# A change to a kernel

A Trainium2 kernel in raw Bass. Each change is traced through the code before it is run; then its result is given, and at the end why.

## The inputs

From the reference program:

~~~python
kernel_name = 'mk_sandwich_d2_jaxref_r8_4b14be'
~~~

The reference program's inputs, by name, type and shape:

~~~text
L0_attn_seq: float32 [2, 2048, 128]
L0_attn_norm_w: float32 [128]
L0_attn_w_qkv: float32 [128, 3072]
L0_attn_pm_k: float32 [16, 16, 64]
L0_attn_pm_v: float32 [16, 16, 64]
L0_attn_w_out: float32 [1024, 128]
L0_attn_b_out: float32 [128]
L0_ffn_g1: float32 [128]
L0_ffn_g2: float32 [128]
L0_ffn_Wq: float32 [128, 128]
L0_ffn_Wkc: float32 [32, 128]
L0_ffn_Wvc: float32 [32, 128]
L0_ffn_Wo: float32 [128, 128]
L0_ffn_Wr: float32 [8, 128]
L0_ffn_expert_bias: float32 [8]
L0_ffn_sW1: float32 [128, 128]
L0_ffn_sW2: float32 [128, 128]
L0_ffn_sW3: float32 [128, 128]
L0_ffn_eW1: float32 [8, 128, 128]
L0_ffn_eW2: float32 [8, 128, 128]
L0_ffn_eW3: float32 [8, 128, 128]
L1_attn_Wq: float32 [2, 128, 128]
L1_attn_Wk: float32 [128, 128]
L1_attn_Wv: float32 [128, 128]
L1_attn_Wo: float32 [128, 256]
L1_ffn_router_W: float32 [128, 8]
L1_ffn_router_b: float32 [8]
L1_ffn_ln_g: float32 [8, 128]
L1_ffn_ln_b: float32 [8, 128]
L1_ffn_W1: float32 [8, 128, 512]
L1_ffn_b1: float32 [8, 512]
L1_ffn_W2: float32 [8, 512, 128]
L1_ffn_b2: float32 [8, 128]
~~~

## The kernel

This version passes the check below. Parts that the changes do not touch are left out, as marked.

~~~python
import numpy as np
import concourse.bass as bass
import concourse.mybir as mybir
from contextlib import ExitStack
F32 = mybir.dt.float32
F32R = mybir.dt.float32r
BF16 = mybir.dt.bfloat16
U32 = mybir.dt.uint32
ALU = mybir.AluOpType
ACT = mybir.ActivationFunctionType
AXX = mybir.AxisListType.X
P = 128
# ... lines 13 to 17 left out
BLK = 512
BPT = BLK // P
NBLK = BATCH * SEQ // BLK
BB = SEQ // BLK
# ... lines 22 to 59 left out
FILL = [("pt", 0), ("pt", 1), ("ot", 0), ("pt", 2), ("pt", 3), ("ot", 1), ("pt", 4)]
# ... lines 61 to 67 left out
def local_attention(nc, dr, X, g):
    m = Mem(nc, "a_")
    with m:
# ... lines 71 to 196 left out
        pt = m.sb("pt", [P, H0 + 2, P])
# ... lines 198 to 219 left out
        exp_done = m.sem("exp_done")
# ... lines 221 to 261 left out
        with nc.Block() as block:
# ... lines 263 to 274 left out
            def _(dve):
# ... lines 276 to 302 left out
                def softmax_back(a, s):
                    T = a * ST + s
                    dve.wait_ge(exp_done, (T + 1) * H0)
# ... lines 306 to 413 left out
            def _(act):
# ... lines 415 to 417 left out
                def exps(a, s, j):
                    act.wait_ge(s_max, (a * ST + s) * QUADS + j + 1)
                    for k in range(8):
                        slot = 8 * j + k
                        nc.scalar.activation(e[:, s, slot, :], sbank[:, 2 * j + k // 4, k % 4 * KEYS0:(k % 4 + 1) * KEYS0],
                                             ACT.Exp, bias=mx[:, s, slot:slot + 1]).then_inc(exp_done, 1)
                def evacuate(a, s, *fills):
                    for i in fills:
# ... lines 426 to 428 left out
                        nh = 2 if (kind, q) == ("pt", 4) else 4
                        to = pt if kind == "pt" else ot
# ... lines 431 to 466 left out
            def _(pe):
# ... lines 468 to 496 left out
                def scores(b, s, j):
                    T = b * ST + s
                    if T > 0:
                        pe.wait_ge(exp_done, (T - 1) * H0 + 8 * j + 8)
# ... lines 501 to 517 left out
                def fill(a, s, *fills):
                    T = a * ST + s
                    for i in fills:
# ... lines 521 to 526 left out
                        if kind == "pt":
# ... lines 528 to 530 left out
                        else:
                            pe.wait_ge(fill_copied, T * FILLS + FILL.index(("pt", 2 * q + 1)) + 1)
                            if (s, q) == (0, 0):
                                pe.wait_ge(v_copied, (a + 1) * 2 * ST)
                            for pr in range(4 * q, 4 * q + 4):
                                for hh in range(2):
                                    h = 2 * pr + hh
                                    last = nc.tensor.matmul(
                                        bank[64 * hh:64 * hh + 64, (pr % 4) * P:(pr % 4 + 1) * P],
                                        v[:, a % 3, s, h * DH0:(h + 1) * DH0], pt[:, slot_of(h), :], start=True, stop=True)
                        last.then_inc(fill_mm, 1)
                def out_project(a, s):
# ... lines 543 to 549 left out
                    for i in range(2):
                        last = nc.tensor.matmul(bank[:, 0:D], pt[:, H0 + i, :], pmvw[:, i, :], start=False, stop=(i == 1))
# ... lines 552 to 579 left out
                    if older:
                        out_project(z, 1)
                    if nxt is not None:
                        turn(nxt)
                    if old:
                        scores(a, 1, 0)
                    if live:
                        project(b, 4)
                    if old:
                        scores(a, 1, 1)
                    if live:
                        project(b, 5)
                    if old:
                        fill(a, 0, 0)
                    if live:
                        project(b, 6)
                    if old:
                        fill(a, 0, 1)
                    if live:
                        project(b, 7)
                    if old:
                        fill(a, 0, 2, 3, 4)
                    if live:
                        scores(b, 0, 0)
                    if old:
                        fill(a, 0, 5, 6)
                        out_project(a, 0)
                    if live:
                        scores(b, 0, 1)
class Stats:
    CHUNKS = 4
    CT = TILES // CHUNKS
    def __init__(self, m, t, g):
        self.passed = g["passed_dve"]
        self.mean = m.sb("mean", [P, TILES, 2])
        self.rs = m.sb("rs", [P, 2, TILES])
        self.r, self.rr = self.rs[:, 0, :], self.rs[:, 1, :]
        self.half = m.sb("half", [P, TILES])
        self.ve = m.sb("ve", [P, 2, TILES])
        self.bst = t.sb("bst", [P, TILES, 6])
        self.vt = t.sb("vt", [P, TILES])
        self.step = t.sem("stat_step")
        self.powed = t.sem("stat_pow")
        self.chunk_steps = 2 * self.CT + 3
def stats_vector(nc, dve, X, S, eps2, mid=None, chunks=range(4)):
    if 0 in chunks:
        nc.vector.memset(S.half[:, :], -0.5).then_inc(S.step, 1)
    for c in chunks:
        at = 1 + c * S.chunk_steps
        tiles = slice(c * S.CT, (c + 1) * S.CT)
        for i in range(tiles.start, tiles.stop):
            nc.vector.bn_stats(S.bst[:, i, :], X[:, i, :]).then_inc(S.step, 1)
        for i in range(tiles.start, tiles.stop):
            dve.wait_ge(S.step, at + i - tiles.start + 1)
            nc.vector.bn_aggr(S.mean[:, i, :], S.bst[:, i, :]).then_inc(S.step, 1)
        dve.wait_ge(S.step, at + 2 * S.CT)
        nc.vector.tensor_scalar(S.vt[:, tiles], S.mean[:, tiles, 1], 1e-5, eps2, ALU.add, ALU.mult).then_inc(S.step, 1)
        nc.vector.tensor_scalar(S.ve[:, 0, tiles], S.mean[:, tiles, 1], 1e-5, None, ALU.add).then_inc(S.step, 1)
        dve.wait_ge(S.step, at + 2 * S.CT + 2)
        nc.vector.tensor_tensor(S.ve[:, 1, tiles], S.vt[:, tiles], S.mean[:, tiles, 1], ALU.add).then_inc(S.step, 1)
    if mid:
        mid()
def stats_pool(nc, pool, S, rows=slice(0, 2), chunks=range(4)):
    n = rows.stop - rows.start
    for c in chunks:
        tiles = slice(c * S.CT, (c + 1) * S.CT)
        pool.wait_ge(S.step, 1 + (c + 1) * S.chunk_steps)
        nc.gpsimd.tensor_tensor(S.rs[:, rows, tiles], S.ve[:, rows, tiles],
                                S.half[:, 0:n * S.CT].rearrange("p (a b) -> p a b", b=S.CT),
                                ALU.pow).then_inc(S.powed, 1)
HB = 4
DK = D // HB
QROWS = 3 * DK
SCALE_B = 1.0 / np.sqrt(np.float32(DK))
KT = SEQ // P
NCH = SEQ // BLK
NE = 8
UNITS = 2 * BB
P1 = 2 * BPT * NCH
RING = 6
# ... lines 660 to 668 stand in the diff
    with m:
        xn = m.sb("xn", [P, 2, BPT, D])
        xh = m.sb("xh", [P, SEQ], F32R)
        xl = m.sb("xl", [P, SEQ], F32R)
        ks = m.sb("ks", [QROWS + 2, SEQ], F32R)
        qs = [m.sb(f"qs{w}", [QROWS + 2, HB, UQ], F32R) for w in range(3)]
        vt = m.sb("vt", [P, 2, BLK])
        v1 = m.sb("v1", [P, KT, DK])
        ones = m.sb("ones", [P, DK])
        pt = m.sb("pt", [P, RING, HB, UQ])
        psum = m.sb("psum", [P, SUMS, HB, UQ])
        mxp = m.sb("mxp", [P, HB * UT, NCH])
        mt = m.sb("mt", [P, UT, HB * DK])
        ots = m.sb("ots", [P, 2, UQ])
        rd = m.sb("rd", [P, UT, HB])
        p1b = m.ps("p1b", 2)
        stb = m.ps("stb", 4)
        pvb = m.ps("pvb")
        misc = m.ps("misc")
        negm = misc[:, BLK - HB * UT:BLK].rearrange("p (h t) -> p h t", t=UT)
        r_done = m.sem("r_done")
        normed = m.sem("normed")
        zeroed = m.sem("zeroed")
        xn_ready = m.sem("xn_ready")
        xt_mm = m.sem("xt_mm")
        xh_ready = m.sem("xh_ready")
        xl_ready = m.sem("xl_ready")
        kv_mm = m.sem("kv_mm")
        k_hi = m.sem("k_hi")
        k_lo = m.sem("k_lo")
        vt_ready = m.sem("vt_ready")
        vt_mm = m.sem("vt_mm")
        v_ready = m.sem("v_ready")
        q_mm = m.sem("q_mm")
        q_hi = m.sem("q_hi")
        q_lo = m.sem("q_lo")
        p1_mm = m.sem("p1_mm")
        p1_max = m.sem("p1_max")
        m_neg = m.sem("m_neg")
        m_split = m.sem("m_split")
        mt_mm = m.sem("mt_mm")
        m_row0 = m.sem("m_row0")
        m_row1 = m.sem("m_row1")
        summed = m.sem("summed")
        den_mm = m.sem("den_mm")
        st_mm = m.sem("st_mm")
        exp_done = m.sem("exp_done")
        pv_mm = m.sem("pv_mm")
        den_last = m.sem("den_last")
        pv_evac = m.sem("pv_evac")
        post_mm = m.sem("post_mm")
        rd_done = m.sem("rd_done")
        post_done = m.sem("post_done")
        PAIRS_OF_TILES = KT // 2
        def pass_bank(r):
            return misc[:, :] if r % 3 == 2 else p1b[:, r % 3, :]
        def q_bank(hh):
            return p1b[:, hh, :]
# ... lines 727 to 733 stand in the diff
        LATE = {0: (2, 2), 1: (2, 2), 2: (2, 2), 3: (3, 3), 4: (2, 2)}
        ALL = {0: (3, 3), 1: (3, 3), 2: (3, 4), 3: (4, 3), 4: (3, 3)}
        TURN = 5
        def planned(table):
            return sum(sum(x) for x in table.values())
        def passes_at(u, g, half):
            if g >= TURN:
                return (u + 2, EARLY[g][half]) if u + 2 < UNITS else (None, 0)
            if u + 1 >= UNITS:
                return None, 0
            return u + 1, (ALL if u == 0 else LATE)[g][half]
        with nc.Block() as block:
            @block.vector
            def _(dve):
                def norm(b, i):
                    n = b * BB + i
                    if b > 0 and i == 0:
                        dve.wait_ge(S.powed, S.CHUNKS)
                    if i >= 2:
                        dve.wait_ge(xt_mm, n - 1)
                    for s in range(BPT):
                        tile = n * BPT + s
                        nc.vector.tensor_scalar(xn[:, i % 2, s, :], X[:, tile, :], S.mean[:, tile, 0:1],
                                                S.rr[:, tile:tile + 1], ALU.subtract, ALU.mult).then_inc(xn_ready, 1)
                def x_low(b, i):
                    dve.wait_ge(xh_ready, b * BB + i + 1)
                    cols = slice(i * BLK, (i + 1) * BLK)
                    nc.vector.tensor_tensor(xl[:, cols], stb[:, i, :], xh[:, cols].bitcast(F32),
                                            ALU.subtract).then_inc(xl_ready, 1)
                def kv_read(b, i):
                    n = b * BB + i
                    cols = slice(i * BLK, (i + 1) * BLK)
                    dve.wait_ge(kv_mm, n + 1)
                    if i >= 2:
                        dve.wait_ge(vt_mm, n - 1)
                    nc.vector.tensor_copy(vt[QROWS:P, i % 2, :], p1b[QROWS:P, i % 2, :]).then_inc(vt_ready, 1)
                    dve.wait_ge(k_hi, n + 1)
                    nc.vector.tensor_tensor(ks[DK:2 * DK, cols], p1b[DK:2 * DK, i % 2, :],
                                            ks[DK:2 * DK, cols].bitcast(F32), ALU.subtract).then_inc(k_lo, 1)
                def v_read(b, i):
                    dve.wait_ge(vt_mm, b * BB + i + 1)
                    nc.vector.tensor_copy(v1[:, i * BPT:(i + 1) * BPT, :],
                                          vbank(i)[:, 0:BPT * DK].rearrange("p (a b) -> p a b", b=DK)).then_inc(v_ready, 1)
                def load(b):
                    norm(b, 0)
                    norm(b, 1)
                    x_low(b, 0)
                    for i in range(BB):
                        if i + 2 < BB:
                            norm(b, i + 2)
                        if i + 1 < BB:
                            x_low(b, i + 1)
                        kv_read(b, i)
                        if i > 0:
                            v_read(b, i - 1)
                    v_read(b, BB - 1)
                def q_low(V):
                    for hp in range(2):
                        dst = qs[V % 3][2 * DK:3 * DK, 2 * hp:2 * hp + 2, :]
                        dve.wait_ge(q_hi, V * 2 + hp + 1)
                        nc.vector.tensor_tensor(dst, q_bank(hp)[2 * DK:3 * DK, :].rearrange("p (h q) -> p h q", h=2),
                                                dst.bitcast(F32), ALU.subtract).then_inc(q_lo, 1)
                def maxima(V, first, end):
                    for r in range(first, end):
                        dve.wait_ge(p1_mm, V * P1 + r + 1)
                        nc.vector.tensor_reduce(mxp[:, r // NCH, r % NCH:r % NCH + 1], pass_bank(r), AXX,
                                                ALU.max).then_inc(p1_max, 1)
                def top(V):
                    dve.wait_ge(p1_max, V * P1 + P1)
                    nc.vector.tensor_reduce(misc[:, BLK - HB * UT:BLK], mxp[:, :, :], AXX, ALU.max,
                                            negate=True).then_inc(m_neg, 1)
                    dve.wait_ge(m_neg, V + 1)
                    nt = negm.rearrange("p h t -> p t h")
                    hi, lo = mt[:, :, 0:HB * DK:DK], mt[:, :, 1:HB * DK:DK]
                    nc.vector.tensor_copy(hi.bitcast(F32R), nt).then_inc(m_split, 1)
                    dve.wait_ge(m_split, V * 2 + 1)
                    nc.vector.tensor_tensor(lo.bitcast(F32R), nt, hi, ALU.subtract).then_inc(m_split, 1)
                def max_row(V):
                    dve.wait_ge(mt_mm, V + 1)
                    for h in (0, 1):
                        nc.vector.tensor_copy(qs[V % 3][QROWS:QROWS + 2, h, :], misc[h * DK:h * DK + 2, 0:UQ]).then_inc(m_row0, 1)
                def post(U):
                    b, n = U // UNITS, block_of(U)
# ... lines 817 to 824 left out
                NORMS = UNITS - 3
# ... lines 826 to 843 left out
                for b in range(BATCH):
                    load(b)
                    V = b * UNITS
# ... lines 847 to 852 left out
                    for u in range(UNITS):
                        U = b * UNITS + u
                        if u > 0:
                            begun = planned(EARLY)
                            if u + 1 < UNITS:
# ... lines 858 to 862 left out
                        if u + 1 < UNITS:
                            maxima(U + 1, begun, P1)
                            top(U + 1)
                        if u + 2 < UNITS:
                            q_low(U + 2)
                        if u + 1 < UNITS:
                            max_row(U + 1)
                        if u + 2 < UNITS:
                            maxima(U + 2, 0, planned(EARLY))
                        between(b, u)
                    post(U)
            @block.scalar
            def _(act):
                def x_high(b, i):
                    act.wait_ge(xt_mm, b * BB + i + 1)
                    nc.scalar.activation(xh[:, i * BLK:(i + 1) * BLK], stb[:, i, :], ACT.Copy).then_inc(xh_ready, 1)
                def load(b):
                    x_high(b, 0)
                    x_high(b, 1)
                    for i in range(BB):
                        if i + 2 < BB:
                            x_high(b, i + 2)
                        n = b * BB + i
                        act.wait_ge(kv_mm, n + 1)
                        act.wait_ge(vt_ready, n + 1)
                        nc.scalar.activation(ks[0:QROWS, i * BLK:(i + 1) * BLK], p1b[0:QROWS, i % 2, :],
                                             ACT.Copy).then_inc(k_hi, 1)
                def q_high(V):
                    for hp in range(2):
                        act.wait_ge(q_mm, V * 2 + hp + 1)
                        nc.scalar.activation(qs[V % 3][0:QROWS, 2 * hp:2 * hp + 2, :],
                                             q_bank(hp)[0:QROWS, :].rearrange("p (h q) -> p h q", h=2),
                                             ACT.Copy).then_inc(q_hi, 1)
                def max_row(V):
                    act.wait_ge(mt_mm, V + 1)
                    for h in (2, 3):
                        nc.scalar.activation(qs[V % 3][QROWS:QROWS + 2, h, :], misc[h * DK:h * DK + 2, 0:UQ],
                                             ACT.Copy).then_inc(m_row1, 1)
                def evacuate(U):
                    act.wait_ge(den_last, U + 1)
                    if U > 0:
                        act.wait_ge(post_mm, U)
                    nc.scalar.activation(ots[:, :, :], pvb[:, :].rearrange("p (k q) -> p k q", k=2), ACT.Copy).then_inc(pv_evac, 1)
                for b in range(BATCH):
                    load(b)
                    q_high(b * UNITS)
                    max_row(b * UNITS)
                    q_high(b * UNITS + 1)
                    for u in range(UNITS):
                        U = b * UNITS + u
                        if u > 0:
                            evacuate(U - 1)
                        for i in range(KT):
                            T = U * KT + i
                            act.wait_ge(st_mm, T + 1)
                            if T >= RING:
                                act.wait_ge(pv_mm, T - RING + 1)
                                act.wait_ge(summed, sums_with(T - RING))
                            nc.scalar.activation(pt[:, T % RING, :, :].rearrange("p (b h) q -> p b (h q)", b=2),
                                                 stb[:, 2 * (i % 2):2 * (i % 2) + 2, :], ACT.Exp,
                                                 scale=float(SCALE_B)).then_inc(exp_done, 1)
                            if i == 3 and U in (2, 3):
                                later.high2(nc, act, U - 2)
                            if i == 3 and U == 4:
                                later.high(nc, act, 0)
                            if i == 3 and 4 <= U < 8:
                                later.high(nc, act, U - 3)
                            if i == 2 * TURN and u + 2 < UNITS:
                                q_high(U + 2)
                            if i == 2 * TURN + 1 and u + 1 < UNITS:
                                max_row(U + 1)
                    evacuate(U)
            @block.gpsimd
            def _(pool):
                nc.gpsimd.memset(ones[:, :], 1.0).then_inc(zeroed, 1)
                nc.gpsimd.memset(mt[:, :, :], 0.0).then_inc(zeroed, 1)
                pool.wait_ge(zeroed, 2)
                nc.gpsimd.memset(ks[QROWS:QROWS + 2, :].bitcast(F32), 1.0).then_inc(zeroed, 1)
                pool.wait_ge(zeroed, 3)
                def between(U):
                    if U in (2, 3):
                        stats_pool(nc, pool, S, rows=slice(1, 2), chunks=(U,))
                    if U in (4, 5):
                        half = slice(BT * (U - 4), BT * (U - 3))
                        pool.wait_ge(S.step, 1 + S.CHUNKS * S.chunk_steps)
                        nc.gpsimd.tensor_tensor(S.r[:, half], S.ve[:, 0, half], S.half[:, half], ALU.pow).then_inc(r_done, 1)
                    if U in (6, 7):
# ... lines 950 to 969 stand in the diff
                pe.wait_ge(zeroed, 3)
                def turn_in(b, i):
                    for s in range(BPT):
                        pe.wait_ge(xn_ready, (b * BB + i) * BPT + s + 1)
                        last = nc.tensor.transpose(stb[:, i, s * P:(s + 1) * P], xn[:, i % 2, s, :], ident[:, :])
                    last.then_inc(xt_mm, 1)
                def turn_values(b, i):
                    n = b * BB + i
                    if i >= 2:
                        pe.wait_ge(v_ready, n - 1)
                    pe.wait_ge(vt_ready, n + 1)
                    for s in range(BPT):
                        last = nc.tensor.transpose(vbank(i)[:, s * DK:(s + 1) * DK], vt[QROWS:P, i % 2, s * P:(s + 1) * P],
                                                   ident[QROWS:P, QROWS:P])
                    last.then_inc(vt_mm, 1)
                def load(b):
                    turn_in(b, 0)
                    turn_in(b, 1)
                    for i in range(BB):
                        n = b * BB + i
                        cols = slice(i * BLK, (i + 1) * BLK)
                        if i + 2 < BB:
                            turn_in(b, i + 2)
                        pe.wait_ge(xh_ready, n + 1)
                        pe.wait_ge(xl_ready, n + 1)
                        if i >= 2:
                            pe.wait_ge(k_lo, n - 1)
                        matmul_split(nc, p1b[:, i % 2, :], wkv[0][:, :], wkv[1][:, :], xh[:, cols],
                                     xl[:, cols]).then_inc(kv_mm, 1)
                        if i > 0:
                            turn_values(b, i - 1)
                    turn_values(b, BB - 1)
                    pe.wait_ge(k_lo, (b + 1) * BB)
                    pe.wait_ge(v_ready, (b + 1) * BB)
                def project(V):
                    n = block_of(V)
                    cols = slice(n * UQ, (n + 1) * UQ)
                    if V > 0:
                        pe.wait_ge(p1_max, V * P1)
                    for hp in range(2):
                        for hh in range(2):
                            h = 2 * hp + hh
                            last = matmul_split(nc, q_bank(hp)[0:QROWS, hh * UQ:(hh + 1) * UQ], wq[0][:, h, :], wq[1][:, h, :],
                                                xh[:, cols], xl[:, cols])
                        last.then_inc(q_mm, 1)
                def first_pass(V, r):
                    if r == 0:
                        pe.wait_ge(q_lo, V * 2 + 2)
                    if r == 2 and V > 0:
                        pe.wait_ge(m_row0, 2 * V)
                        pe.wait_ge(m_row1, 2 * V)
                    if r >= 3:
                        pe.wait_ge(p1_max, V * P1 + r - 2)
                    h, t, c = r // (UT * NCH), (r // NCH) % UT, r % NCH
                    nc.tensor.matmul(pass_bank(r), qs[V % 3][0:QROWS, h, t * P:(t + 1) * P],
                                     ks[0:QROWS, c * BLK:(c + 1) * BLK], start=True, stop=True).then_inc(p1_mm, 1)
                def max_rows(V):
                    pe.wait_ge(m_split, V * 2 + 2)
                    for t in range(UT):
                        last = nc.tensor.transpose(misc[:, t * P:(t + 1) * P], mt[:, t, :], ident[:, :])
                    last.then_inc(mt_mm, 1)
                def scores(U, i):
                    if i == 0:
                        pe.wait_ge(m_row0, 2 * U + 2)
                        pe.wait_ge(m_row1, 2 * U + 2)
                    if U * KT + i >= 2:
                        pe.wait_ge(exp_done, U * KT + i - 1)
                    for hp in range(2):
                        last = nc.tensor.matmul(stb[:, 2 * (i % 2) + hp, :], ks[:, i * P:(i + 1) * P],
                                                qs[U % 3][:, 2 * hp:2 * hp + 2, :].rearrange("p h q -> p (h q)"),
                                                start=True, stop=True)
                    last.then_inc(st_mm, 1)
                def values(U, i):
                    T = U * KT + i
                    if i == 0 and U > 0:
                        pe.wait_ge(post_done, U)
                    pe.wait_ge(exp_done, T + 1)
                    for h in range(HB):
                        last = nc.tensor.matmul(pvb[h * DK:(h + 1) * DK, 0:UQ], v1[:, i, :], pt[:, T % RING, h, :],
# ... lines 1049 to 1056 stand in the diff
                    last.then_inc(den_mm, 1)
                def last_sums(U):
                    for i in (KT - 2, KT - 1):
                        for h in range(HB):
                            last = nc.tensor.matmul(pvb[h * DK:(h + 1) * DK, UQ:2 * UQ], ones[:, :],
                                                    pt[:, (U * KT + i) % RING, h, :], start=False, stop=(i == KT - 1),
                                                    skip_group_check=True)
                    last.then_inc(den_last, 1)
# ... lines 1065 to 1071 stand in the diff
                    for t in range(UT):
                        for k in range(2):
                            last = nc.tensor.transpose(pvb[:, (2 * t + k) * P:(2 * t + k + 1) * P],
                                                       ots[:, k, t * P:(t + 1) * P], ident[:, :])
                    last.then_inc(post_mm, 1)
                for b in range(BATCH):
                    load(b)
                    V = b * UNITS
                    project(V)
                    for r in range(P1):
                        first_pass(V, r)
                    max_rows(V)
                    project(V + 1)
                    done = [0] * UNITS
                    for u in range(UNITS):
                        U = V + u
                        def passes(g, half):
                            w, count = passes_at(u, g, half)
                            for _ in range(count):
                                first_pass(V + w, done[w])
                                done[w] += 1
                        for gi in range(PAIRS_OF_TILES):
                            if gi == 0 and u > 0:
                                close(U - 1)
                            scores(U, 2 * gi)
                            scores(U, 2 * gi + 1)
                            if gi == TURN and u + 2 < UNITS:
                                project(U + 2)
                            if gi == TURN and u + 1 < UNITS:
                                max_rows(U + 1)
                            passes(gi, 0)
                            if gi == 0 and u > 0:
                                post(U - 1)
# ... lines 1105 to 1112 stand in the diff
                    pe.wait_ge(post_done, (b + 1) * UNITS)
HR = 4
GBR = 4
UP_LAG = 3
KEEP_LAG = 4
TURN_AT = 3
BACK_AT = 2
FIN_LAG = 15
POW_PART = 4
APPLY0 = {6: (0, 1), 7: (2,), 8: (3,)}
ADD_PART = 8
def ffn_mixture(nc, dr, X, g, S, w, ao, x2):
    m = Mem(nc, "b2_")
    with m:
        w1, w2, wr, wo, ebias = w["w13"], w["w2"], w["wr"], w["wo"], w["ebias"]
        nh = m.sb("nh", [P, TILES * P], F32R)
        nl = m.sb("nl", [P, TILES * P], F32R)
        lg = m.sb("lg", [P, TILES, NE])
        gate = m.sb("gate", [P, TILES, NE])
        with Mem(nc, "b2a_") as t:
            GS = 2
            NG = NBLK // GS
            aot = t.sb("aot", [P, 2 * GS, BLK])
            sq = t.sb("sq", [P, GS, BPT, D])
            ss = t.sb("ss", [P, NBLK, BPT])
            sv = t.sb("sv", [P, NBLK, BPT])
            r2 = t.sb("r2", [P, NBLK, BPT])
            xn = t.sb("xn", [P, 2 * GS, BPT, D])
            lt = t.sb("lt", [32, 2 * GS, BLK])
            bk = t.ps("bk", 2 * GRP)
            at_mm = t.sem("at_mm")
            at_ready = t.sem("at_ready")
            o_mm = t.sem("o_mm")
            x2_done = t.sem("x2_done")
            sq_done = t.sem("sq_done")
            sum_done = t.sem("sum_done")
            var_done = t.sem("var_done")
            powed = t.sem("powed")
            xn_done = t.sem("xn_done")
            xt_mm = t.sem("xt_mm")
            xh_done = t.sem("xh_done")
            xl_done = t.sem("xl_done")
            l_mm = t.sem("l_mm")
            l_copied = t.sem("l_copied")
            lt_mm = t.sem("lt_mm")
            l_done = t.sem("l_done")
            def blocks(g):
                return range(g * GS, (g + 1) * GS)
            def tiles(n):
                return slice(n * BPT, (n + 1) * BPT)
            def cols(n):
                return slice(n * BLK, (n + 1) * BLK)
            def turned(n):
                return bk[:, 2 * (n % (2 * GS)), :]
            def product(n):
                return bk[:, 2 * (n % (2 * GS)) + 1, :]
            with nc.Block() as block:
                @block.scalar
                def _(act):
                    def outputs(g):
                        for n in blocks(g):
                            act.wait_ge(at_mm, n + 1)
                            nc.scalar.activation(aot[:, n % (2 * GS), :], turned(n), ACT.Copy).then_inc(at_ready, 1)
                    def high(g):
                        for n in blocks(g):
                            act.wait_ge(xt_mm, n + 1)
                            nc.scalar.activation(nh[:, cols(n)], turned(n), ACT.Copy).then_inc(xh_done, 1)
                    def logits(g):
                        for n in blocks(g):
                            act.wait_ge(l_mm, n + 1)
                            nc.scalar.activation(lt[:, n % (2 * GS), :], product(n)[0:32, :], ACT.Copy).then_inc(l_copied, 1)
                    outputs(0)
                    outputs(1)
                    high(0)
                    high(1)
                    logits(0)
                    outputs(2)
                    logits(1)
                    outputs(3)
                    high(2)
# ... lines 1193 to 1332 left out
        total = m.sem("total")
# ... lines 1334 to 1342 left out
        def gated_before(i):
            n, k = divmod(i, NX)
# ... lines 1345 to 1350 left out
        with nc.Block() as block:
# ... lines 1352 to 1367 left out
            def _(act):
# ... lines 1369 to 1385 left out
                for t in range(ITEMS + KEEP_LAG):
# ... lines 1387 to 1393 left out
                    n, k = divmod(t - KEEP_LAG + 1, NX)
                    if k == 0 and n >= 1:
                        keep_down(n - 1)
                    n, k = divmod(t, NX)
# ... lines 1398 to 1400 left out
            def _(pool):
# ... lines 1402 to 1405 left out
                for t in range(ITEMS + FIN_LAG):
                    n, k = divmod(t, NX)
# ... lines 1408 to 1413 left out
                    n, k = divmod(t - FIN_LAG, NX)
# ... lines 1415 to 1419 left out
            def _(dve):
# ... lines 1421 to 1432 left out
                def finish(n, part):
                    if part == 0:
# ... lines 1435 to 1437 left out
                        nc.vector.tensor_tensor(acc[:, n % 2, :, :], fb.rearrange("p (s d) -> p s d", d=D),
                                                x2[:, n * BPT:(n + 1) * BPT, :], ALU.add).then_inc(total, 1)
                    elif part <= BPT:
                        dve.wait_ge(total, n + 1)
# ... lines 1442 to 1447 left out
                for t in range(ITEMS + FIN_LAG + NX):
# ... lines 1449 to 1452 left out
                    n, part = divmod(t - FIN_LAG, NX)
# ... lines 1454 to 1456 left out
            def _(pe):
                ident = g["ident"]
                def up(j):
                    n, k = divmod(j, NX)
# ... lines 1461 to 1466 left out
                def down(i):
                    n, k = divmod(i, NX)
# ... lines 1469 to 1480 left out
                def turn_back(n):
                    pe.wait_ge(dT_done, n + 1)
                    if n > 0:
                        pe.wait_ge(total, n)
# ... lines 1485 to 1492 left out
                for i in range(ITEMS):
                    n, k = divmod(i, NX)
# ... lines 1495 to 1554 left out
        T = TILES
# ... lines 1556 to 1577 left out
        T, step, exps, iota = TILES, self.step, self.exps, self.g["iota"]
# ... lines 1579 to 1671 left out
def attention_weights(nc, dr, X, g, S, later, w, wq, wkv):
        with Mem(nc, "b0_") as t:
# ... lines 1674 to 1680 left out
            with nc.Block() as block:
# ... lines 1682 to 1689 left out
                def _(dve):
# ... lines 1691 to 1695 left out
                    for k, (raw, dst) in enumerate(sets):
# ... lines 1697 to 1702 left out
                def _(act):
                    for k, (raw, dst) in enumerate(sets):
# ... lines 1705 to 1710 left out
def causal_attention(nc, dr, X, g, W, LF):
    with Mem(nc, "c_") as m:
# ... lines 1713 to 1770 left out
        pt = m.sb("pt", [P, 2, BLK])
# ... lines 1772 to 1798 left out
        exp_done = m.sem("exp_done")
# ... lines 1800 to 1809 left out
        first = [HC * sum(chunks[:r]) for r in range(KT + 1)]
        NC = first[KT]
        pairs = [(r + 2) // 2 for r in range(KT)]
        firstp = [sum(pairs[:r]) for r in range(KT + 1)]
# ... lines 1814 to 1829 left out
        def copied_before(K):
            return sum(1 for k in range(K) if not by_act(k)), sum(1 for k in range(K) if by_act(k))
# ... lines 1832 to 1835 left out
        with nc.Block() as block:
# ... lines 1837 to 1841 left out
            def _(dve):
# ... lines 1843 to 1953 left out
                def denominators(b, r):
                    w, n = r % 2, b * KT + r
                    dve.wait_ge(exp_done, b * NC + first[r + 1])
# ... lines 1957 to 1986 left out
                for b in range(BATCH):
                    load(b)
                    maxima(b, 0, [(h, 0) for h in range(HC)])
                    for r in range(KT):
                        for s in range(pairs[r]):
                            K = firstp[r] + s
                            if not by_act(K):
# ... lines 1994 to 1997 left out
                                nc.vector.tensor_copy(pt[:, K % 2, 0:wd], tb[:, K % 2, 0:wd]).then_inc(pt_copied, 1)
# ... lines 1999 to 2034 left out
            def _(act):
# ... lines 2036 to 2069 left out
                def exps(b, r, todo):
                    w = r % 2
                    for h, c in todo:
# ... lines 2073 to 2078 left out
                        nc.scalar.activation(p[w][:, h, c * BLK:c * BLK + wd], sb4[:, (first[r] + h * chunks[r] + c) % 4, 0:wd],
                                             ACT.Exp, bias=nb[:, w, h:h + 1], scale=SCALE_C,
                                             accum_out=ps[:, w, h, c:c + 1]).then_inc(exp_done, 1)
# ... lines 2082 to 2086 left out
                for b in range(BATCH):
                    load(b)
                    exps(b, 0, [(h, 0) for h in range(HC)])
                    for r in range(KT):
# ... lines 2091 to 2094 left out
                        for s in range(pairs[r]):
                            K = firstp[r] + s
                            if by_act(K):
# ... lines 2098 to 2101 left out
                                nc.scalar.activation(pt[:, K % 2, 0:wd], tb[:, K % 2, 0:wd], ACT.Copy).then_inc(pt_shared, 1)
# ... lines 2103 to 2107 left out
            def _(pe):
# ... lines 2109 to 2138 left out
                def scores(b, r, h, c):
                    k = first[r] + h * chunks[r] + c
                    if k >= 4:
                        pe.wait_ge(exp_done, b * NC + k - 3)
# ... lines 2143 to 2152 left out
                def transposes(b, r, s):
                    K = firstp[r] + s
                    c = 2 * s // BPT
                    pe.wait_ge(exp_done, b * NC + first[r] + chunks[r] + c + 1)
# ... lines 2157 to 2167 left out
                def values(b, r, s):
# ... lines 2169 to 2176 left out
                    for a in range(pair_of(r, s)):
                        t = 2 * s + a
                        last = nc.tensor.matmul(pv[:, 0:HC * P], v[:, t, :], pt[:, K % 2, a * HC * P:(a + 1) * HC * P],
# ... lines 2180 to 2238 left out
STEPS_AT = [1 + sum(2 * (b - a) + 3 for a, b in CHUNKS[:c]) for c in range(len(CHUNKS) + 1)]
# ... lines 2240 to 2258 left out
CHOICE_AT = [sum(2 * n + 9 for n in SIZES[:h]) for h in range(BATCH + 1)]
SCANS = [(n - 1).bit_length() for n in SIZES]
ARR_AT = [sum(9 + k for k in SCANS[:h]) for h in range(BATCH + 1)]
# ... lines 2262 to 2317 left out
class LastFront:
# ... lines 2319 to 2407 left out
    def turn(self, nc, pe, h, tiles, bank):
        for s, t in enumerate(tiles):
# ... lines 2410 to 2415 left out
    def product(self, nc, pe, number, tiles, nt, lg_b):
        pe.wait_ge(self.W.tables_in, 16 * 6)
        pe.wait_ge(self.copied, number + 1)
        for s, t in enumerate(tiles):
# ... lines 2420 to 2541 left out
def ffn_layer1(nc, dr, X, g, W, F, out):
    with Mem(nc, "d_") as m:
# ... lines 2544 to 2548 left out
        total = m.sb("total", [P, 2, NE])
# ... lines 2550 to 2610 left out
        with nc.Block() as block:
            @block.sync
            def _(sp):
                def weights(j):
                    if j >= WRING:
                        sp.wait_ge(yt_done, j - WRING + 1)
                    expert = nc.values_load(slot_u[0:1, 0, j:j + 1], engines=[mybir.EngineType.SP], min_val=0, max_val=NE - 1,
                                            skip_runtime_bounds_check_because="the table's entries count eight sums at most and wrap")
# ... lines 2619 to 2751 left out
            def _(dve):
                def first_slots():
# ... lines 2754 to 2757 left out
                    nc.vector.tensor_copy(total[:, 0, :], F.totals(0)).then_inc(tab_a, 1)
                    dve.wait_ge(tab_a, 1)
                    nc.vector.tensor_tensor(F.base[:, :], total[:, 0, :], table[:, T_CAP], ALU.add).then_inc(tab_a, 1)
                    nc.vector.tensor_tensor(least[:, :, :], total[:, 0, :, None].to_broadcast([P, NE, W2]),
                                            table[:, None, T_FULL].to_broadcast([P, NE, W2]), ALU.is_ge).then_inc(tab_a, 1)
                    nc.vector.tensor_tensor(over[:, :, :], total[:, 0, :, None].to_broadcast([P, NE, W2]),
# ... lines 2764 to 2795 left out
                def late_needs():
                    nc.vector.tensor_tensor(total[:, 1, :], F.totals(1), total[:, 0, :], ALU.add).then_inc(tab_b, 1)
# ... lines 2798 to 2800 left out
                    nc.vector.tensor_tensor(over[:, :, :], total[:, 1, :, None].to_broadcast([P, NE, w]),
# ... lines 2802 to 3065 left out
~~~

## The check

Each version is built for the chip and then run in the instruction-level simulator with its race detector on. The run must end, and the outputs must be finite and agree with the reference within bounds. A version can fail by a data race, a semaphore race, a deadlock, NaN or inf, wrong values, a read of memory that it has not written, or a refusal by the build. The simulator fills memory that was never written with NaN and refuses most reads of bytes that still belong to an earlier tile.

## Change 1, to the kernel above

~~~diff
--- before.py
+++ after.py
@@ -660,9 +660,12 @@
 UQ = 256
 UT = UQ // P
 SUMS = 3
-QUADS_OF_TILES = 3
-ADDS = 3 * QUADS_OF_TILES + 1
-SUMS_PER_UNIT = QUADS_OF_TILES + 1
+FOURS = [(0, 4), (4, 8), (8, 12), (12, 14)]
+TWINS = [(i, i + 2) for i in range(0, KT - 2, 2)]
+SHORT = 2
+SUMMED = [TWINS if u >= UNITS - SHORT else FOURS for u in range(UNITS)] * 2
+SUMS_BEFORE = [sum(len(x) for x in SUMMED[:U]) for U in range(2 * UNITS + 1)]
+ADDS_BEFORE = [sum(b - a - 1 for x in SUMMED[:U] for a, b in x) for U in range(2 * UNITS + 1)]
 GRP = 4
 def mqa_attention(nc, dr, X, g, S, wq, wkv, ao, later, x2):
     m = Mem(nc, "b1_")
@@ -727,7 +730,8 @@
         def vbank(i):
             return misc if i % 2 == 0 else pvb
         def sums_with(T):
-            return T // KT * ADDS + min(3 * (T % KT // 4) + max(T % 4, 1), ADDS)
+            U, i = divmod(T, KT)
+            return min(ADDS_BEFORE[U] + sum(min(b - 1, max(i, a + 1)) - a for a, b in SUMMED[U] if a <= i), ADDS_BEFORE[U + 1])
         def block_of(U):
             return U % UNITS
         EARLY = {5: (0, 2), 6: (2, 2), 7: (2, 2)}
@@ -950,20 +954,21 @@
                         later.low2(nc, pool, U - 6)
                 for U in range(BATCH * UNITS):
                     between(U)
-                    for j in range(SUMS_PER_UNIT):
-                        T, n = U * KT + 4 * j, U * SUMS_PER_UNIT + j
+                    adds = ADDS_BEFORE[U]
+                    for j, (a, b) in enumerate(SUMMED[U]):
+                        T, n = U * KT + a, SUMS_BEFORE[U] + j
                         total = psum[:, n % SUMS, :, :]
                         pool.wait_ge(exp_done, T + 2)
                         if n >= SUMS:
                             pool.wait_ge(den_mm, n - SUMS + 1)
                         nc.gpsimd.tensor_tensor(total, pt[:, T % RING, :, :], pt[:, (T + 1) % RING, :, :],
                                                 ALU.add).then_inc(summed, 1)
-                        if j < QUADS_OF_TILES:
-                            for i in (2, 3):
-                                pool.wait_ge(exp_done, T + i + 1)
-                                pool.wait_ge(summed, U * ADDS + 3 * j + i - 1)
-                                nc.gpsimd.tensor_tensor(total, total, pt[:, (T + i) % RING, :, :],
-                                                        ALU.add).then_inc(summed, 1)
+                        for i in range(2, b - a):
+                            pool.wait_ge(exp_done, T + i + 1)
+                            pool.wait_ge(summed, adds + i - 1)
+                            nc.gpsimd.tensor_tensor(total, total, pt[:, (T + i) % RING, :, :],
+                                                    ALU.add).then_inc(summed, 1)
+                        adds += b - a - 1
             @block.tensor
             def _(pe):
                 ident = g["ident"]
@@ -1049,8 +1054,8 @@
                                                 start=(i == 0), stop=(i == KT - 1), skip_group_check=True)
                     last.then_inc(pv_mm, 1)
                 def sums(U, j):
-                    n = U * SUMS_PER_UNIT + j
-                    pe.wait_ge(summed, U * ADDS + min(3 * j + 3, ADDS))
+                    n = SUMS_BEFORE[U] + j
+                    pe.wait_ge(summed, ADDS_BEFORE[U] + sum(b - a - 1 for a, b in SUMMED[U][:j + 1]))
                     for h in range(HB):
                         last = nc.tensor.matmul(pvb[h * DK:(h + 1) * DK, UQ:2 * UQ], ones[:, :], psum[:, n % SUMS, h, :],
                                                 start=False, stop=False, skip_group_check=True)
@@ -1065,7 +1070,7 @@
                 def close(U):
                     values(U, KT - 2)
                     values(U, KT - 1)
-                    sums(U, SUMS_PER_UNIT - 1)
+                    sums(U, len(SUMMED[U]) - 1)
                     last_sums(U)
                 def post(U):
                     pe.wait_ge(pv_evac, U + 1)
@@ -1105,8 +1110,9 @@
                             if gi > 0:
                                 values(U, 2 * gi - 2)
                                 values(U, 2 * gi - 1)
-                            if gi >= 3 and gi % 2 == 1:
-                                sums(U, (gi - 3) // 2)
+                            for j, (a, b) in enumerate(SUMMED[U]):
+                                if b // 2 + 1 == gi:
+                                    sums(U, j)
                             passes(gi, 1)
                     close(U)
                     post(U)
~~~

### Trace

1. Hunks in order.
 - Constants: `QUADS_OF_TILES`, `ADDS`, `SUMS_PER_UNIT` go. `FOURS`, `TWINS`, `SHORT`, `SUMMED`, `SUMS_BEFORE`, `ADDS_BEFORE` come.
 - `sums_with(T)`: the `summed` value that Act awaits before reusing a `pt` slot.
 - Pool loop: adds into `psum` slots; semaphores `exp_done`, `den_mm`, `summed`.
 - PE `sums(U, j)`: slot index and `summed` threshold; writes `pvb[:, UQ:2*UQ]`.
 - PE `close`: index of the last sum.
 - PE unit loop: the condition for `sums` becomes a `for j, (a, b)` loop.

2. Constants. The old last sum covered tiles 12 and 13, and `last_sums` covers `KT - 2, KT - 1`, so KT = 16, SEQ = 2048, BB = 4, UNITS = 8. `TWINS` is (0,2), (2,4), ..., (12,14), seven ranges. Units 6, 7, 14, 15 use TWINS and the others FOURS. FOURS gives 4 sums and 3+3+3+1 = 10 adds, matching the old `ADDS`; TWINS gives 7 sums and 7 adds. `SUMS_BEFORE[6]` = 24, `[7]` = 31, `[8]` = 38. `ADDS_BEFORE[6]` = 60, `[7]` = 67, `[8]` = 74. All names exist at module level before use, and index 16 exists.

3. Does `sums_with` release a slot too early? FOURS: i=0 gives min(3, max(0,1)) = 1; i=3 gives 3; i=4 gives 3+1 = 4; i=13 gives 10; i=14 and 15 stay at 10. These equal the old values. TWINS: i=0 and 1 give 1, i=2 gives 2, i=13 gives 7. Each count includes the add that reads the tile. Tiles 14 and 15 are also read by `last_sums`, but their slots are rewritten by tiles 4 and 5 of the next unit, whose exp waits on `st_mm`; that matmul is issued after `close` on PE, where the Trainium skill (TensorE) says matmuls complete in program order. The slot release holds.

4. Pool adds. FOURS with j=1, U=0: `adds` is 3, so i=2 awaits 4 and i=3 awaits 5, as the old `3 * j + i - 1`. TWINS has an empty inner range, so one add per range, reading tiles a and a+1 after `exp_done >= T + 2`. Can a `psum` slot be overwritten while PE reads it? Add n awaits `den_mm >= n - 2`, so sum n-3 is complete. For n=24 that is 22, i.e. unit 5's j=1; for n=26 it is 24, unit 5's last sum in `close`. The ring closes at both the FOURS-to-TWINS boundary and at n=38 (awaits 36, unit 7's j=4).

5. PE thresholds. FOURS gives 3, 6, 9, 10 above the base; TWINS gives j+1. Both name the add that finishes slot n. `close` uses j=3 or j=6.

6. Placement. FOURS: `b // 2 + 1` is 3, 5, 7, 8; the 8 never meets gi in 0..7, and `close` issues j=3. TWINS gives 2, 3, 4, 5, 6, 7 and 8, so j=0..5 in the loop and j=6 in `close`. Each sum is issued once. Does a sum precede the clearing `start=True` of `values(U, 0)`? That matmul is issued at gi=1 and the earliest sum at gi=2, so the bits of columns UQ onward are clear at the first sum and it overwrites. `values(U, 0)` also awaits `post_done >= U`, so the earlier readers of `pvb` are finished.

7. Does the tighter schedule deadlock over slots? In TWINS, exp of tile 2j+6 needs add j, which needs sum j-3, issued at gi=j-1; the scores of tile 2j+6 come at gi=j+3. Sum j at gi=j+2 needs exps to 2j+1, already awaited by `values(U, 2*gi - 1)`. No cycle arises here. The waits inside `later.low2` are not printed, so nothing is claimed of them.

8. Names in the new PE loop: which scope do `a` and `b` belong to? The loop is a plain `for j, (a, b) in enumerate(SUMMED[U]):` statement in the body of `_(pe)`, not a comprehension, so it rebinds locals of that function. The enclosing statement is `for b in range(BATCH):` in the same function. `load(b)` and `V = b * UNITS` run before the rebinding; `U = V + u` and `passes` use V, so the units themselves remain right.
 After the first gi of unit 0, b is the last range's end, 14 for FOURS and for TWINS alike. It stays 14 through u=7.

9. What reads `b` afterwards? After `close(U)` and `post(U)`, the printed unchanged line `pe.wait_ge(post_done, (b + 1) * UNITS)` stands inside the batch loop. At the end of batch 0 it formerly awaited 1 * 8 = 8. Now it awaits (14 + 1) * 8 = 120.
 Can `post_done` reach 120? The increment is in left-out lines of DVE's `post`, but the unit-by-unit wait `pe.wait_ge(post_done, U)` and the old final wait of 8 for 8 units fix the count at one per unit. After batch 0 it stands at 8, and with all 16 units it would be 16. PE blocks with 8 against 120.

10. Consequence. PE never reaches `load(1)`, so no further `turn_in` raises `xt_mm`; Act's `x_high(1, 0)` awaits `xt_mm >= 5` for ever, and DVE cannot get through batch 1's load either. Python's `for` resumes its iterator with b=1, but that only affects emitted code behind the blocked wait. The same 120 is awaited again at the end.
 The pool function's similar `for j, (a, b)` has no outer `b` in its printed loop, whose counter is U, so that copy is harmless.

11. Weighing. Slot counts, thresholds, PSUM clearing and the ring all close. The one fault is the rebinding of `b` in the PE function, met on every schedule at the end of batch 0: an unsatisfiable wait of 120 on `post_done`. No earlier race or wrong read was found. The forecast is a hang.

Verdict before the run: it deadlocks (chance of passing: 3 in 100).

### Result

The version deadlocked.

~~~text
DeadlockException: Deadlock detected!
simulate(): machine quiescent with 20 timeline(s) still parked — deadlock:
  core 0 I-10596: parked on SemWait { wait: SyncWait { sync_type: semaphore, id: 113, ant_name: Some("mb1_xt_mm"), wait_mode: sem_ge_imm, wait_value: Some(5), wait_reg: None }, receive_overhead_ns: 8 }
  core 0 I-11446: parked on SemWait { wait: SyncWait { sync_type: semaphore, id: 135, ant_name: Some("mb1_exp_done"), wait_mode: sem_ge_imm, wait_value: Some(130), wait_reg: None }, receive_overhead_ns: 8 }
  core 0 I-13725: parked on SemWait { wait: SyncWait { sync_type: semaphore, id: 141, ant_name: Some("mb1_post_done"), wait_mode: sem_ge_imm, wait_value: Some(120), wait_reg: None }, receive_overhead_ns: 12 }
  core 0 I-15797: parked on SemWait { wait: SyncWait { sync_type: semaphore, id: 97, ant_name: Some("barrier_Pool_Activation_PE_DVE_SP_release"), wait_mode: sem_ge_imm, wait_value: Some(1), wait_reg: None }, receive_overhead_ns: 0 }
  core 0 I-9247: parked on SemWait { wait: SyncWait { sync_type: semaphore, id: 114, ant_name: Some("mb1_xh_ready"), wait_mode: sem_ge_imm, wait_value: Some(5), wait_reg: None }, receive_overhead_ns: 7 }
[cut]
~~~

## Trying a fix

Steps 8 and 9 found this fault: the message's `mb1_post_done` wait of 120 is `(14 + 1) * UNITS`. The waits for 5 on `mb1_xt_mm` and `mb1_xh_ready` and for 130 on `mb1_exp_done` are batch 1's starved starts. The listing is cut. The loop needs names other than `b`.

~~~diff
--- before.py
+++ after.py
@@ -1111,6 +1111,6 @@
                                 values(U, 2 * gi - 2)
                                 values(U, 2 * gi - 1)
-                            for j, (a, b) in enumerate(SUMMED[U]):
-                                if b // 2 + 1 == gi:
+                            for j, (start, end) in enumerate(SUMMED[U]):
+                                if end // 2 + 1 == gi:
                                     sums(U, j)
                             passes(gi, 1)
~~~

With `b` left to the batch loop, the final waits become 8 and 16, which one increment per unit reaches. The sums keep their places and counts. Batch 1 now runs for the first time, so a fault in its ring of `psum` slots or at the return from `TWINS` to `FOURS` could show; the thresholds there count out as consistent. Left-out waits in `later.low2` remain a small risk. A pass is likely. Chance of passing: 92 in 100.

The patched version passed the check.

The pass confirms that the rebinding caused the hang, and that no further fault shows in the simulator once batch 1 runs; the patched version was not run on a chip. Renaming the loop's targets cures the fault, adds no order and gives up nothing of the change. Another place to mend is the final wait: `V + UNITS` gives the same 8 and 16, since `V` is set before the rebinding.

## Why change 1 failed

The rule is Python scoping, read from the code: an ordinary `for` statement rebinds names of its function, including the variable of a loop around it. Before the change no printed inner loop there assigned `b`. The wait value is fixed in the emitted program, so a chip would hang as well; the Trainium skill's page on debugging hangs lists unsatisfiable semaphore waits as a cause. No chip run was made.

The trace in hindsight. Steps 8 and 9 decided it, and they hold.

Step 9 relied on the `post_done` increment, which is in left-out lines, and inferred one per unit from the printed waits; the pass of the patched version fits that. Step 7 left the waits inside `later.low2` open. The patched version keeps the same slot counts, thresholds and sum placement, and its run in the simulator met no deadlock or race.

To carry over. When a change adds a `for` statement to a function that emits the kernel, check whether its targets reuse a name that code run later still reads, such as the variable of an enclosing loop, and recompute every value, waits included, that is taken from that name.
